# A change to a kernel

A Trainium2 kernel in Tile for eight cores. Each change is traced through the code before it is run; then its result is given, and at the end why.

## The inputs

From the reference program:

~~~python
kernel_name = 'mk_adaln_d2_jaxref_r8_a4f2d6'
~~~

The reference program's inputs, by name, type and shape, before any split over the cores:

~~~text
L0_attn_q: bfloat16 [8, 512, 128]
L0_attn_wq: bfloat16 [128, 128]
L0_attn_wk: bfloat16 [128, 128]
L0_attn_wv: bfloat16 [128, 128]
L0_attn_wo: bfloat16 [128, 128]
L0_ffn_uzman_embeddings: bfloat16 [8, 128]
L0_ffn_W1: bfloat16 [8, 128, 512]
L0_ffn_b1: bfloat16 [8, 512]
L0_ffn_W2: bfloat16 [8, 512, 128]
L0_ffn_b2: bfloat16 [8, 128]
L0_ffn_onbellek_durumu: bfloat16 [8]
L0_c: bfloat16 [8, 128]
L0_wmod: bfloat16 [128, 768]
L1_attn_W_qkv: bfloat16 [384, 128]
L1_ffn_W1: bfloat16 [8, 128, 512]
L1_ffn_b1: bfloat16 [8, 512]
L1_ffn_W2: bfloat16 [8, 512, 128]
L1_ffn_b2: bfloat16 [8, 128]
L1_ffn_Wr: bfloat16 [128, 8]
L1_ffn_br: bfloat16 [8]
L1_c: bfloat16 [8, 128]
L1_wmod: bfloat16 [128, 768]
~~~

## The kernel

This version passes the check below.

~~~python
import concourse.bass as bass
import concourse.tile as tile
from concourse import mybir
from concourse.masks import make_identity
F32 = mybir.dt.float32
BF = mybir.dt.bfloat16
FR = mybir.dt.float32r
AF = mybir.ActivationFunctionType
OP = mybir.AluOpType
AX = mybir.AxisListType
ALL = ("core_a", "core_b", "hbm")
BIG = 1.0e30
def input_shard_spec():
    return {
        "L0_attn_q": (ALL, None, None),
        "L0_c": (ALL, None),
        "L1_c": (ALL, None),
    }
def kernel(tc, ins, outs):
    nc = tc.nc
    V, S, G, T = nc.vector, nc.scalar, nc.gpsimd, nc.tensor
    with (
        tc.sbuf_pool(name="const", bufs=1) as cp,
        tc.sbuf_pool(name="work", bufs=2) as wp,
        tc.sbuf_pool(name="att", bufs=4) as ap,
        tc.sbuf_pool(name="hid", bufs=4) as hp,
        tc.psum_pool(name="pbig", bufs=4) as pbig,
        tc.psum_pool(name="pmid", bufs=2) as pmid,
        tc.psum_pool(name="psml", bufs=2) as psml,
    ):
        def big(shape, dt=F32):
            return pbig.tile(shape, dt, tag="b", name="pb_")
        def mid(shape, dt=F32):
            return pmid.tile(shape, dt, tag="b", name="pm_")
        def sml(shape, dt=F32):
            return psml.tile(shape, dt, tag="b", name="ps_")
        every = cp.tile([128, 2, 8, 256], BF, name="every")
        mine = cp.tile([128, 2, 256], BF, name="mine")
        with tc.manual_schedule():
            cT = cp.tile([128, 2], BF, name="cT")
            for l in range(2):
                S.dma_start(out=cT[:, l:l + 1], in_=ins[f"L{l}_c"][:, :].rearrange("a k -> k a"))
            x0 = cp.tile([128, 4, 128], BF, name="x0")
            nc.sync.dma_start(out=x0[:], in_=ins["L0_attn_q"][0].rearrange("(p j) d -> p j d", j=4))
            wmod = []
            for l in range(2):
                wmod.append(cp.tile([128, 768], BF, name=f"wmod{l}"))
            nc.sync.dma_start(out=wmod[0][:], in_=ins["L0_wmod"][:, :])
            wA = cp.tile([128, 4, 128], BF, name="wA")
            for i, n in enumerate(["wq", "wk", "wv", "wo"]):
                nc.sync.dma_start(out=wA[:, i, :], in_=ins["L0_attn_" + n][:, :])
            W1, W2 = [], []
            for l in range(2):
                W1.append(cp.tile([128, 8, 512], BF, name=f"W1_{l}"))
                W2.append(cp.tile([128, 8, 4, 128], BF, name=f"W2_{l}"))
            def load_w(l, hh):
                es = slice(4 * hh, 4 * hh + 4)
                nc.sync.dma_start(out=W2[l][:, es], in_=ins[f"L{l}_ffn_W2"][es].rearrange("e (p c) d -> p e c d", c=4))
                nc.sync.dma_start(out=W1[l][:, es, :], in_=ins[f"L{l}_ffn_W1"][es].rearrange("e d h -> d e h"))
            b1sb, b2sb = [], []
            for l in range(2):
                b1sb.append(cp.tile([8, 512], BF, name=f"b1sb{l}"))
                b2sb.append(cp.tile([8, 128], BF, name=f"b2sb{l}"))
            emb = cp.tile([8, 128], BF, name="emb")
            onb = cp.tile([128, 8], BF, name="onb")
            brb = cp.tile([128, 8], BF, name="brb")
            wr = cp.tile([128, 8], BF, name="wr")
            wB = cp.tile([128, 3, 128], BF, name="wB")
            load_w(0, 0)
            nc.sync.dma_start(out=wmod[1][:], in_=ins["L1_wmod"][:, :])
            nc.sync.dma_start(out=emb[:], in_=ins["L0_ffn_uzman_embeddings"][:, :])
            nc.sync.dma_start(out=b1sb[0][:], in_=ins["L0_ffn_b1"][:, :])
            nc.sync.dma_start(out=b2sb[0][:], in_=ins["L0_ffn_b2"][:, :])
            nc.sync.dma_start(out=onb[:], in_=ins["L0_ffn_onbellek_durumu"][:].unsqueeze(0).to_broadcast([128, 8]))
            load_w(0, 1)
            nc.sync.dma_start(out=wB[:], in_=ins["L1_attn_W_qkv"].rearrange("(i e) d -> e i d", i=3))
            nc.sync.dma_start(out=b1sb[1][:], in_=ins["L1_ffn_b1"][:, :])
            nc.sync.dma_start(out=b2sb[1][:], in_=ins["L1_ffn_b2"][:, :])
            nc.sync.dma_start(out=brb[:], in_=ins["L1_ffn_br"][:].unsqueeze(0).to_broadcast([128, 8]))
            nc.sync.dma_start(out=wr[:], in_=ins["L1_ffn_Wr"][:, :])
            load_w(1, 0)
            load_w(1, 1)
            eps = cp.tile([128, 1], F32, name="eps")
            V.memset(eps[:], 1e-5)
            dum = cp.tile([128, 1], F32, name="dum")
            S.preload_act_table_set("natural_log_exp_and_others")
            onesb = cp.tile([128, 128], BF, name="onesb")
            V.memset(onesb[:], 1.0)
            onesr = cp.tile([128, 128], FR, name="onesr")
            V.tensor_copy(onesr[:], onesb[:])
            mhalf = cp.tile([128, 4], F32, name="mhalf")
            V.memset(mhalf[:], -0.5)
            half = cp.tile([128, 4], F32, name="half")
            V.memset(half[:], 0.5)
            idf = cp.tile([128, 128], F32, name="idf")
            make_identity(nc, idf[:])
            idb = cp.tile([128, 128], BF, name="idb")
            V.tensor_copy(idb[:], idf[:])
            e1 = cp.tile([128, 2], F32, name="e1m")
            S.activation(e1[:], cT[:], AF.Exp, scale=-1.0)
            G.tensor_scalar(e1[:], e1[:], 1.0, None, OP.add)
            sf = cp.tile([128, 2], F32, name="sf")
            V.reciprocal(e1[:], e1[:])
            G.tensor_tensor(sf[:], cT[:], e1[:], OP.mult)
            sl = cp.tile([128, 2, 2], BF, name="sl")
            G.tensor_copy(sl[:, :, 0], sf[:])
            G.tensor_tensor(sl[:, :, 1], sf[:], sl[:, :, 0], OP.subtract)
            mod = [None, None]
            def modulation(l):
                pm = sml([128, 6, 2])
                for i in range(6):
                    T.matmul(pm[:, i, :], wmod[l][:, i * 128:(i + 1) * 128], sl[:, l, :], start=True, stop=True)
                m = cp.tile([128, 6], F32, name=f"mod{l}")
                V.tensor_reduce(m[:], pm[:], AX.X, OP.add)
                V.tensor_scalar(m[:, 1:6:3], m[:, 1:6:3], 1.0, None, OP.add)
                s2 = cp.tile([128, 2], F32, name=f"s2_{l}")
                gab = cp.tile([128, 2], F32, name=f"gab_{l}")
                g = m[:, 2:6:3]
                V.tensor_scalar(s2[:], g, 0.0, -0.5, OP.is_ge, OP.add)
                V.scalar_tensor_tensor(gab[:], g, -1.0, g, OP.mult, OP.max)
                V.tensor_scalar(gab[:], gab[:], 2.0, 0.5, OP.mult, OP.max)
                V.tensor_tensor(gab[:], gab[:], s2[:], OP.mult)
                mod[l] = (m, gab)
            def stats(x, mv, j):
                st = ap.tile([128, 6], F32, name="st")
                V.bn_stats(st[:], x[:, j, :])
                V.bn_aggr(mv[:, j, :], st[:])
            def rstd_act(mv, rs, js):
                lnv = wp.tile([128, 4], F32, name="lnv")
                S.activation(lnv[:, js], mv[:, js, 1], AF.Ln, bias=eps[:])
                S.activation(rs[:, js], lnv[:, js], AF.Exp, scale=-0.5)
            def rstd_pool(mv, rs, js):
                G.tensor_scalar(rs[:, js], mv[:, js, 1], 1e-5, None, OP.add)
                G.tensor_tensor(rs[:, js], rs[:, js], mhalf[:, js], OP.pow)
            def xnorm_v(xn, x, mv, rs, j):
                V.tensor_scalar(xn[:, j, :], x[:, j, :], mv[:, j, 0:1], rs[:, j:j + 1], OP.subtract, OP.mult)
            def xnorm_s(xn, x, rs, nmr, j):
                S.activation(xn[:, j, :], x[:, j, :], AF.Identity, bias=nmr[:, j:j + 1], scale=rs[:, j:j + 1])
            def nmr_(mv, rs, nmr, js):
                V.scalar_tensor_tensor(nmr[:, js], mv[:, js, 0], -1.0, rs[:, js], OP.mult, OP.mult)
            def lnset(nm):
                return (wp.tile([128, 4, 2], F32, name=nm + "mv"), wp.tile([128, 4], F32, name=nm + "rs"),
                        wp.tile([128, 4], F32, name=nm + "nmr"))
            def prep_b1(l):
                pb = sml([128, 4, 8], BF)
                for c in range(4):
                    T.transpose(pb[:, c, :], b1sb[l][:].rearrange("e (p c) -> e c p", c=4)[:, c, :], idb[0:8, 0:8])
                t = cp.tile([128, 4, 8], F32, name=f"b1T{l}")
                V.tensor_copy(t[:], pb[:])
                return t
            def prep_gb(l):
                dg = cp.tile([128, 128], FR, name=f"dg{l}")
                V.tensor_scalar(dg[:], idf[:], mod[l][1][:, 1:2], None, OP.mult)
                pg = sml([128, 128])
                T.matmul(pg[:], onesr[:], dg[:], start=True, stop=True)
                gbb = cp.tile([128, 128], BF, name=f"gbb{l}")
                V.tensor_copy(gbb[:], pg[:])
                b2g = cp.tile([8, 128], F32 if l else FR, name=f"b2g{l}")
                V.tensor_tensor(b2g[:], b2sb[l][:], pg[0:8, :], OP.mult)
                W2g = cp.tile([128, 8, 4, 128], BF, name=f"W2g{l}")
                for e in range(8):
                    G.tensor_tensor(W2g[:, e], W2[l][:, e], gbb[:].unsqueeze(1).to_broadcast([128, 4, 128]), OP.mult)
                return b2g, W2g
            mv, rs, nmr = lnset("a0")
            for j in range(4):
                stats(x0, mv, j)
            rstd_act(mv, rs, slice(0, 4))
            modulation(0)
            nmr_(mv, rs, nmr, slice(0, 4))
            xn = wp.tile([128, 4, 128], F32, name="xnf")
            for j in (2, 3):
                xnorm_s(xn, x0, rs, nmr, j)
            for j in (0, 1):
                xnorm_v(xn, x0, mv, rs, j)
            m0, gab0 = mod[0]
            pa = sml([128, 128])
            T.matmul(pa[:], wA[:, 0, :], wA[:, 1, :], start=True, stop=True)
            A0 = cp.tile([128, 128], FR, name="A0")
            S.activation(A0[:], pa[:], AF.Copy, scale=8.0 ** -0.5)
            pv = mid([128, 128], BF)
            T.transpose(pv[:], wA[:, 2, :], idb[:])
            wvT0 = cp.tile([128, 128], FR, name="wvT0")
            S.copy(wvT0[:], pv[:])
            pt = sml([128, 4, 128])
            for j in range(4):
                T.transpose(pt[:, j, :], xn[:, j, :], idf[:])
            hT = wp.tile([128, 512], FR, name="hT0")
            hTv = hT[:].rearrange("d (p j) -> d p j", j=4)
            src = pt[:].rearrange("d j p -> d p j")
            V.tensor_scalar(hTv[:, 0:64, :], src[:, 0:64, :], m0[:, 1:2], m0[:, 0:1], OP.mult, OP.add)
            S.activation(hTv[:, 64:128, :], src[:, 64:128, :], AF.Identity, bias=m0[:, 0:1], scale=m0[:, 1:2])
            pg = mid([128, 512])
            for q in range(2):
                T.matmul(pg[:, 256 * q:256 * q + 256], A0[:], hT[:, 256 * q:256 * q + 256], start=True, stop=True)
            GT = wp.tile([128, 512], FR, name="GT0")
            S.copy(GT[:, 0:256], pg[:, 0:256])
            V.tensor_copy(GT[:, 256:512], pg[:, 256:512])
            pS = []
            def score0(i):
                t = big([128, 512])
                T.matmul(t[:], GT[:, 128 * i:128 * i + 128], hT[:], start=True, stop=True)
                pS.append(t)
            score0(0)
            score0(1)
            pv = sml([128, 4, 128])
            for k in range(4):
                T.matmul(pv[:, k, :], hT[:, k * 128:(k + 1) * 128], wvT0[:], start=True, stop=True)
            score0(2)
            wog = cp.tile([128, 128], F32, name="wog")
            V.tensor_scalar(wog[:], wA[:, 3, :], gab0[:, 0:1], None, OP.mult)
            pw = sml([128, 128])
            T.transpose(pw[:], wog[:], idf[:])
            V0 = wp.tile([128, 4, 128], FR, name="V0")
            S.copy(V0[:], pv[:])
            woT = cp.tile([128, 128], F32, name="woT")
            S.copy(woT[:], pw[:])
            P = [None] * 4
            wj = [None] * 4
            Z = [None] * 4
            def soft0(i):
                nm = ap.tile([128, 1], F32, name="nm")
                V.tensor_reduce(nm[:], pS[i][:], AX.X, OP.max, negate=True)
                P[i] = ap.tile([128, 512], FR, name="P0")
                sm = ap.tile([128, 1], F32, name="sm")
                S.activation(P[i][:], pS[i][:], AF.Exp, bias=nm[:], accum_out=sm[:])
                return sm
            def wscale(i, sm):
                rc = ap.tile([128, 1], F32, name="rc")
                V.reciprocal(rc[:], sm[:])
                wj[i] = ap.tile([128, 128], FR, name="wj")
                V.tensor_scalar(wj[i][:], woT[:], rc[:], None, OP.mult)
            def zmat(i, eng):
                pz = mid([128, 4, 128])
                for k in range(4):
                    T.matmul(pz[:, k, :], P[i][:, k * 128:(k + 1) * 128], wj[i][:], start=True, stop=True)
                return pz
            Zt = [wp.tile([128, 4, 2, 128], FR, name="Z") for _ in range(2)]
            def zev(i, pz, eng):
                dst = Zt[i // 2][:, :, i % 2, :]
                if eng == "s":
                    S.copy(dst, pz[:])
                else:
                    V.tensor_copy(dst, pz[:])
            x1 = wp.tile([128, 4, 128], F32, name="x1")
            mvb, rsb, nmrb = lnset("b0")
            def ymat(h):
                py = sml([128, 2, 128])
                for k in range(4):
                    T.matmul(py[:], V0[:, k, :], Zt[h][:, k], start=(k == 0), stop=(k == 3))
                return py
            def x1make(h, py):
                for jj in range(2):
                    j = 2 * h + jj
                    V.tensor_tensor(x1[:, j, :], py[:, jj, :], x0[:, j, :], OP.add)
                    stats(x1, mvb, j)
            b1T = [prep_b1(0), None]
            b2g0, W2g0 = prep_gb(0)
            W2g = [W2g0, None]
            embf = cp.tile([8, 2, 128], F32, name="embf")
            G.tensor_copy(embf[:, 0, :], emb[:])
            esq = cp.tile([8, 128], F32, name="esq")
            en = cp.tile([8, 1], F32, name="en")
            G.tensor_tensor(esq[:], embf[:, 0, :], embf[:, 0, :], OP.mult)
            V.tensor_reduce(en[:], esq[:], AX.X, OP.add)
            G.tensor_tensor(en[:], en[:], half[0:8, 0:1], OP.pow)
            G.tensor_scalar(en[:], en[:], 1e-8, None, OP.add)
            V.reciprocal(en[:], en[:])
            V.tensor_scalar(embf[:, 1, :], embf[:, 0, :], en[:], None, OP.mult)
            pe = sml([128, 2, 8])
            for k in range(2):
                T.transpose(pe[:, k, :], embf[:, k, :], idf[0:8, 0:8])
            rw0 = cp.tile([128, 16], F32, name="rw0")
            V.tensor_copy(rw0[:], pe[:].rearrange("p a b -> p (a b)"))
            onb01 = cp.tile([128, 8], F32, name="onb01")
            V.tensor_scalar(onb01[:], onb[:], 0.1, None, OP.mult)
            s0 = soft0(0)
            s1 = soft0(1)
            wscale(0, s0)
            z0 = zmat(0, None)
            score0(3)
            wscale(1, s1)
            z1 = zmat(1, None)
            s2 = soft0(2)
            zev(0, z0, "s")
            zev(1, z1, "s")
            s3 = soft0(3)
            wscale(2, s2)
            z2 = zmat(2, None)
            wscale(3, s3)
            y0 = ymat(0)
            z3 = zmat(3, None)
            zev(2, z2, "s")
            x1make(0, y0)
            zev(3, z3, "s")
            lo, hi = slice(0, 2), slice(2, 4)
            rstd_act(mvb, rsb, lo)
            y1 = ymat(1)
            S.preload_act_table_set("gelu_and_others")
            xnb = wp.tile([128, 4, 128], F32, name="xnf")
            nmr_(mvb, rsb, nmrb, lo)
            xnorm_s(xnb, x1, rsb, nmrb, 0)
            xnorm_v(xnb, x1, mvb, rsb, 1)
            def moe_T(l, xn, h, hT, hF, engs):
                m = mod[l][0]
                pt = sml([128, 2, 128])
                for jj in range(2):
                    T.transpose(pt[:, jj, :], xn[:, 2 * h + jj, :], idf[:])
                src = pt[:].rearrange("d j p -> d (j p)")
                c = slice(256 * h, 256 * h + 256)
                V.tensor_scalar(hT[:, c], src, m[:, 4:5], m[:, 3:4], OP.mult, OP.add)
                S.activation(hF[:, c], src, AF.Identity, bias=m[:, 3:4], scale=m[:, 4:5])
            def up(l, e, hid, hT, h, plan):
                if h is None:
                    for c in range(4):
                        ph = big([128, 512])
                        T.matmul(ph[:], W1[l][:, e].rearrange("d (p c) -> d c p", c=4)[:, c, :], hT[:], start=True, stop=True)
                        act(l, e, c, hid[:, c, :], ph[:], plan[c])
                else:
                    tk = slice(256 * h, 256 * h + 256)
                    for cc in range(2):
                        ph = big([128, 2, 256])
                        for c in range(2):
                            T.matmul(ph[:, c, :], W1[l][:, e].rearrange("d (p c) -> d c p", c=4)[:, 2 * cc + c, :], hT[:, tk], start=True, stop=True)
                        for c in range(2):
                            act(l, e, 2 * cc + c, hid[:, 2 * cc + c, tk], ph[:, c, :], plan[2 * cc + c])
            def act(l, e, c, dst, src, eng):
                b = b1T[l][:, c, e:e + 1]
                if eng == "s":
                    S.activation(dst, src, AF.Gelu if l == 0 else AF.Relu, bias=b)
                else:
                    V.tensor_scalar(dst, src, b, 0.0, OP.add, OP.max)
            def down(l, e, hid, js):
                po = mid([128, len(js), 128])
                for n, j in enumerate(js):
                    for c in range(4):
                        T.matmul(po[:, n, :], hid[:, c, j * 128:(j + 1) * 128], W2g[l][:, e, c, :], start=(c == 0), stop=(c == 3))
                return po
            hTm = wp.tile([128, 512], BF, name="hTm")
            hF = wp.tile([128, 512], F32, name="hF")
            moe_T(0, xnb, 0, hTm, hF, None)
            hids = {}
            for e in range(2):
                hids[e] = hp.tile([128, 4, 512], BF, name="hid")
            up(0, 0, hids[0], hTm, 0, "ssss")
            x1make(1, y1)
            rstd_pool(mvb, rsb, hi)
            for j in (2, 3):
                xnorm_v(xnb, x1, mvb, rsb, j)
            up(0, 1, hids[1], hTm, 0, "ssss")
            moe_T(0, xnb, 1, hTm, hF, None)
            up(0, 0, hids[0], hTm, 1, "ssss")
            b8 = [128, 4, 8]
            sq = wp.tile([128, 512], BF, name="sq")
            G.tensor_tensor(sq[:], hF[:], hF[:], OP.mult)
            pr = sml([128, 4, 32])
            for j in range(4):
                T.matmul(pr[:, j, 0:16], hF[:, j * 128:(j + 1) * 128], rw0[:], start=True, stop=True)
            up(0, 1, hids[1], hTm, 1, "ssss")
            pn = sml([128, 4])
            for j in range(4):
                T.matmul(pn[:, j:j + 1], sq[:, j * 128:(j + 1) * 128], onesb[:, 0:1], start=True, stop=True)
            nq = wp.tile([128, 4], F32, name="nq")
            V.tensor_copy(nq[:], pn[:])
            G.tensor_tensor(nq[:], nq[:], half[:], OP.pow)
            V.tensor_scalar(nq[:], nq[:], 1e-8, None, OP.add)
            V.reciprocal(nq[:], nq[:])
            r = wp.tile([128, 4, 16], F32, name="r")
            V.tensor_copy(r[:], pr[:, :, 0:16])
            sc = wp.tile(b8, F32, name="sc")
            mn = wp.tile([128, 4], F32, name="mn")
            V.tensor_reduce(mn[:], r[:, :, 0:8], AX.X, OP.min)
            tmp = wp.tile(b8, F32, name="tmp")
            V.tensor_tensor(tmp[:], r[:, :, 0:8], mn[:].unsqueeze(2).to_broadcast(b8), OP.is_equal)
            V.tensor_tensor(sc[:], r[:, :, 8:16], nq[:].unsqueeze(2).to_broadcast(b8), OP.mult)
            V.tensor_tensor(sc[:], sc[:], onb01[:].unsqueeze(1).to_broadcast(b8), OP.add)
            V.scalar_tensor_tensor(sc[:], tmp[:], -BIG, sc[:], OP.mult, OP.add)
            m1 = wp.tile([128, 4], F32, name="m1")
            V.tensor_reduce(m1[:], sc[:], AX.X, OP.max)
            e1 = wp.tile(b8, F32, name="e1")
            V.tensor_tensor(e1[:], sc[:], m1[:].unsqueeze(2).to_broadcast(b8), OP.is_equal)
            V.scalar_tensor_tensor(sc[:], e1[:], -BIG, sc[:], OP.mult, OP.add)
            m2 = wp.tile([128, 4], F32, name="m2")
            V.tensor_reduce(m2[:], sc[:], AX.X, OP.max)
            e2 = wp.tile(b8, F32, name="e2")
            V.tensor_tensor(e2[:], sc[:], m2[:].unsqueeze(2).to_broadcast(b8), OP.is_equal)
            V.tensor_tensor(m1[:], m1[:], m2[:], OP.subtract)
            w1 = wp.tile([128, 4], F32, name="w1")
            S.activation(w1[:], m1[:], AF.Tanh, scale=0.5)
            w2 = wp.tile([128, 4], F32, name="w2")
            V.tensor_scalar(w2[:], w1[:], -0.5, 0.5, OP.mult, OP.add)
            V.tensor_scalar(w1[:], w1[:], 0.5, 0.5, OP.mult, OP.add)
            V.tensor_tensor(e1[:], e1[:], w1[:].unsqueeze(2).to_broadcast(b8), OP.mult)
            V.tensor_tensor(e2[:], e2[:], w2[:].unsqueeze(2).to_broadcast(b8), OP.mult)
            w = wp.tile(b8, F32, name="w")
            V.tensor_tensor(w[:], e1[:], e2[:], OP.add)
            def acc_init(w, cst, x, js, acc):
                pw_ = sml([8, len(js), 128])
                for n, j in enumerate(js):
                    T.transpose(pw_[:, n, :], w[:, j, :], idf[:])
                wT = wp.tile([8, 4, 128], FR, name="wT")
                V.tensor_copy(wT[:, 0:len(js), :], pw_[:])
                pb = sml([128, len(js), 128])
                for n, j in enumerate(js):
                    T.matmul(pb[:, n, :], wT[:, n, :], cst[:], start=True, stop=True)
                V.tensor_tensor(acc[:, js[0]:js[-1] + 1, :], pb[:], x[:, js[0]:js[-1] + 1, :], OP.add)
            def combine(po, w, e, js, acc, out=None):
                for n, j in enumerate(js):
                    V.scalar_tensor_tensor((out or acc)[:, j, :], po[:, n, :], w[:, j, e:e + 1], acc[:, j, :], OP.mult, OP.add)
            acc = wp.tile([128, 4, 128], F32, name="acc0")
            x2 = acc
            J4 = [0, 1, 2, 3]
            mvc, rsc, nmrc = lnset("a1")
            L1 = {}
            def prep_L1_a():
                modulation(1)
            def prep_L1_b():
                b1T[1] = prep_b1(1)
                L1["b2g"], W2g[1] = prep_gb(1)
                pa = sml([128, 128])
                T.matmul(pa[:], wB[:, 0, :], wB[:, 1, :], start=True, stop=True)
                L1["A"] = cp.tile([128, 128], BF, name="A1")
                V.tensor_scalar(L1["A"][:], pa[:], 128.0 ** -0.5, None, OP.mult)
            def prep_L1_c():
                wvg = cp.tile([128, 128], BF, name="wvg")
                V.tensor_scalar(wvg[:], wB[:, 2, :], mod[1][1][:, 0:1], None, OP.mult)
                pv = sml([128, 128], BF)
                T.transpose(pv[:], wvg[:], idb[:])
                L1["wvT"] = cp.tile([128, 128], BF, name="wvT1")
                V.tensor_copy(L1["wvT"][:], pv[:])
                L1["rw"] = cp.tile([128, 8], F32, name="rw1")
                G.tensor_copy(L1["rw"][:], wr[:])
                L1["br"] = cp.tile([128, 8], F32, name="brf")
                G.tensor_copy(L1["br"][:], brb[:])
                rb = cp.tile([128, 4, 8], BF, name="rb")
                V.tensor_scalar(rb[:], b1T[1][:], 0.0, None, OP.max)
                L1["rb"] = rb
            def prep_L1_d():
                pc = sml([128, 8])
                for e in range(8):
                    for c in range(4):
                        T.matmul(pc[:, e:e + 1], W2g[1][:, e, c, :], L1["rb"][:, c, e:e + 1], start=(c == 0), stop=(c == 3))
                cT_ = cp.tile([128, 8], F32, name="cT_")
                V.tensor_copy(cT_[:], pc[:])
                pc2 = sml([8, 128])
                T.transpose(pc2[:], cT_[:], idf[:])
                cE = cp.tile([8, 128], F32, name="cE")
                V.tensor_copy(cE[:], pc2[:])
                cS = cp.tile([8, 128], F32, name="cS")
                V.tensor_tensor(cS[:], cE[:], L1["b2g"][:], OP.add)
                onesf8 = cp.tile([8, 8], F32, name="onesf8")
                G.memset(onesf8[:], 1.0)
                pc3 = sml([8, 128])
                T.matmul(pc3[:], onesf8[:], cS[:], start=True, stop=True)
                L1["Cd"] = cp.tile([8, 128], FR, name="Cd")
                V.tensor_tensor(L1["Cd"][:], pc3[:], cE[:], OP.subtract)
            for e in range(2, 8):
                hids[e] = hp.tile([128, 4, 512], BF, name="hid")
                if e == 2:
                    up(0, 2, hids[2], hTm, None, "ssss")
                    po = down(0, 0, hids[0], J4)
                    acc_init(w, b2g0, x1, J4, acc)
                    combine(po, w, 0, J4, acc)
                else:
                    up(0, e, hids[e], hTm, None, "ssss")
                po = down(0, e - 1, hids[e - 1], J4)
                combine(po, w, e - 1, J4, acc)
                if e == 3:
                    prep_L1_a()
                if e == 4:
                    prep_L1_b()
                if e == 5:
                    prep_L1_c()
            S.preload_act_table_set("natural_log_exp_and_others")
            po = down(0, 7, hids[7], J4)
            for j in J4:
                V.scalar_tensor_tensor(acc[:, j, :], po[:, j, :], w[:, j, 7:8], acc[:, j, :], OP.mult, OP.add)
                stats(x2, mvc, j)
                if j == 1:
                    rstd_act(mvc, rsc, lo)
            rstd_act(mvc, rsc, hi)
            prep_L1_d()
            m1c = mod[1][0]
            xn = wp.tile([128, 4, 128], BF, name="xn1")
            for j in range(2):
                xnorm_v(xn, x2, mvc, rsc, j)
            nmr_(mvc, rsc, nmrc, hi)
            xnorm_s(xn, x2, rsc, nmrc, 2)
            xnorm_v(xn, x2, mvc, rsc, 3)
            hT = wp.tile([128, 512], BF, name="hT1")
            for h in range(2):
                pt = sml([128, 2, 128], BF)
                for jj in range(2):
                    T.transpose(pt[:, jj, :], xn[:, 2 * h + jj, :], idb[:])
                src = pt[:].rearrange("d j p -> d (j p)")
                dst = hT[:, 256 * h:256 * h + 256]
                if h == 0:
                    S.activation(dst, src, AF.Identity, bias=m1c[:, 0:1], scale=m1c[:, 1:2])
                else:
                    V.tensor_scalar(dst, src, m1c[:, 1:2], m1c[:, 0:1], OP.mult, OP.add)
            pg = mid([128, 512])
            for q in range(2):
                T.matmul(pg[:, 256 * q:256 * q + 256], L1["A"][:], hT[:, 256 * q:256 * q + 256], start=True, stop=True)
            GT = wp.tile([128, 512], BF, name="GT1")
            S.copy(GT[:, 0:256], pg[:, 0:256])
            V.tensor_copy(GT[:, 256:512], pg[:, 256:512])
            Va = wp.tile([128, 4, 136], BF, name="V1")
            G.memset(Va[:, :, 128:130], 1.0)
            pv = mid([128, 4, 128])
            for k in range(4):
                T.matmul(pv[:, k, :], hT[:, k * 128:(k + 1) * 128], L1["wvT"][:], start=True, stop=True)
            S.copy(Va[:, :, 0:128], pv[:])
            x3 = wp.tile([128, 4, 128], F32, name="x3")
            mvd, rsd, nmrd = lnset("b1")
            def scores(h):
                dg = wp.tile([128, 2, 128], BF, name="dgm")
                for ii in range(2):
                    i = 2 * h + ii
                    t = big([128, 512])
                    T.matmul(t[:], GT[:, 128 * i:128 * i + 128], hT[:], start=True, stop=True)
                    nm = ap.tile([128, 1], F32, name="nm")
                    V.tensor_reduce(nm[:], t[:], AX.X, OP.max, negate=True)
                    V.tensor_scalar(dg[:, ii, :], idb[:], nm[:], None, OP.mult)
                return dg
            def st_mm(h):
                ts = []
                for kk in range(2):
                    t = big([128, 2, 256])
                    for k in range(2):
                        T.matmul(t[:, k, :], hT[:, (2 * kk + k) * 128:(2 * kk + k + 1) * 128], GT[:, 256 * h:256 * h + 256], start=(k == 0), stop=False)
                    ts.append(t)
                return ts
            def dg_exp(h, dg, ts):
                PT = wp.tile([128, 4, 256], BF, name="PT")
                for kk in range(2):
                    T.matmul(ts[kk][:], onesb[:], dg[:].rearrange("p i q -> p (i q)").unsqueeze(1).to_broadcast([128, 2, 256]), start=False, stop=True)
                    S.activation(PT[:, 2 * kk:2 * kk + 2, :], ts[kk][:], AF.Exp)
                return PT
            def pvm(h, PT):
                po = mid([128, 2, 130])
                for ii in range(2):
                    for k in range(4):
                        T.matmul(po[:, ii, :], PT[:, k, 128 * ii:128 * ii + 128], Va[:, k, 0:130], start=(k == 0), stop=(k == 3))
                for ii in range(2):
                    j = 2 * h + ii
                    rc = ap.tile([128, 1], F32, name="rc")
                    V.reciprocal(rc[:], po[:, ii, 128:129])
                    V.scalar_tensor_tensor(x3[:, j, :], po[:, ii, 0:128], rc[:], x2[:, j, :], OP.mult, OP.add)
                    stats(x3, mvd, j)
            dga = scores(0)
            ta = st_mm(0)
            PTa = dg_exp(0, dga, ta)
            dgb = scores(1)
            tb = st_mm(1)
            pvm(0, PTa)
            PTb = dg_exp(1, dgb, tb)
            rstd_act(mvd, rsd, lo)
            xn = wp.tile([128, 4, 128], F32, name="xnf")
            hTm = wp.tile([128, 512], BF, name="hTm")
            hF = wp.tile([128, 512], F32, name="hF")
            acc = wp.tile([128, 4, 128], F32, name="acc1")
            wl = wp.tile(b8, F32, name="wl")
            def ln_half(h):
                js = slice(2 * h, 2 * h + 2)
                nmr_(mvd, rsd, nmrd, js)
                xnorm_v(xn, x3, mvd, rsd, 2 * h)
                xnorm_s(xn, x3, rsd, nmrd, 2 * h + 1)
                moe_T(1, xn, h, hTm, hF, None)
            def route_half(h):
                js = slice(2 * h, 2 * h + 2)
                b4 = [128, 2, 8]
                pr = sml([128, 2, 32])
                for n in range(2):
                    j = 2 * h + n
                    T.matmul(pr[:, n, 0:8], hF[:, j * 128:(j + 1) * 128], L1["rw"][:], start=True, stop=True)
                lg = wp.tile(b4, F32, name="lg")
                V.tensor_tensor(lg[:], pr[:, :, 0:8], L1["br"][:].unsqueeze(1).to_broadcast(b4), OP.add)
                mx = wp.tile([128, 2], F32, name="mx")
                V.tensor_reduce(mx[:], lg[:], AX.X, OP.max)
                V.tensor_tensor(wl[:, js, :], lg[:], mx[:].unsqueeze(2).to_broadcast(b4), OP.is_equal)
                acc_init(wl, L1["Cd"], x3, [2 * h, 2 * h + 1], acc)
            ln_half(0)
            mv_ = mine[:].rearrange("p h (j d) -> p (h j) d", j=2)
            order = [(h, e) for h in range(2) for e in range(8)]
            prev = None
            for n, (h, e) in enumerate(order):
                hid = hp.tile([128, 4, 512], BF, name="hid")
                up(1, e, hid, hTm, h, "sssv" if e else "ssvv")
                if n == 0:
                    pvm(1, PTb)
                if e == 0:
                    route_half(h)
                if n == 1:
                    rstd_act(mvd, rsd, hi)
                if n == 3:
                    ln_half(1)
                if prev is not None:
                    ph_, pe_, phid = prev
                    js = [2 * ph_, 2 * ph_ + 1]
                    po = down(1, pe_, phid, js)
                    combine(po, wl, pe_, js, acc, mv_ if pe_ == 7 else None)
                prev = (h, e, hid)
            ph_, pe_, phid = prev
            js = [2, 3]
            po = down(1, pe_, phid, js)
            combine(po, wl, pe_, js, acc, mv_)
        with tc.collective(replica_groups=[list(range(8))], shared_outs=[every[:]], sems=2) as cc:
            incs = []
            for h in range(2):
                incs.append(cc.remote_dma_broadcast_einops(every[:, h], mine[:, h], remote_sem=cc.sems[h], repeat="R p f -> S p R f"))
            for h in range(2):
                cc.wait_inc(cc.sems[h], incs[h], acquire=[every[:, h]])
        for h in range(2):
            nc.sync.dma_start(out=outs[0].rearrange("r (p h j) d -> h p r (j d)", j=2, h=2)[h], in_=every[:, h])
~~~

## The check

Each version is built for the chip and then run in the instruction-level simulator with its race detector on. The run must end, and the outputs must be finite and agree with the reference within bounds. A version can fail by a data race, a semaphore race, a deadlock, NaN or inf, wrong values, a read of memory that it has not written, or a refusal by the build. The simulator fills memory that was never written with NaN and refuses most reads of bytes that still belong to an earlier tile. Tile gives a tile its slot at its first write; tiles of one tag take their slots in the order in which the code first writes them, while other ready work may be reordered; a deadlock over slots is found when the kernel is built. The race detector takes semaphore waits and drains, with what follows from them, as order. Queue order serves between TensorE's matmuls and transposes, except in the row-tile case below; on another engine it does not order a compute instruction's write after an earlier compute instruction's read, whatever the distance. It also counts as data races, when nothing orders them, two engines on one PSUM bank and 32-partition quadrant, reads included; two matmuls from different row tiles of one tiling mode into one bank and quadrant; and two Pool instructions in which different Q7 cores both read or both write the same 16 partitions, the cores being counted from each operand's start partition. A wait on an engine's compute instruction covers its earlier compute instructions. Most reads of SBUF or PSUM bytes last written under another tensor's name are refused, padding included.

## Change 1, to the kernel above

~~~diff
--- before.py
+++ after.py
@@ -37,47 +37,43 @@
         every = cp.tile([128, 2, 8, 256], BF, name="every")
         mine = cp.tile([128, 2, 256], BF, name="mine")
         with tc.manual_schedule():
-            cT = cp.tile([128, 2], BF, name="cT")
-            for l in range(2):
-                S.dma_start(out=cT[:, l:l + 1], in_=ins[f"L{l}_c"][:, :].rearrange("a k -> k a"))
+            cT = [cp.tile([128, 1], BF, name=f"cT{l}") for l in range(2)]
             x0 = cp.tile([128, 4, 128], BF, name="x0")
-            nc.sync.dma_start(out=x0[:], in_=ins["L0_attn_q"][0].rearrange("(p j) d -> p j d", j=4))
-            wmod = []
-            for l in range(2):
-                wmod.append(cp.tile([128, 768], BF, name=f"wmod{l}"))
-            nc.sync.dma_start(out=wmod[0][:], in_=ins["L0_wmod"][:, :])
-            wA = cp.tile([128, 4, 128], BF, name="wA")
-            for i, n in enumerate(["wq", "wk", "wv", "wo"]):
-                nc.sync.dma_start(out=wA[:, i, :], in_=ins["L0_attn_" + n][:, :])
-            W1, W2 = [], []
-            for l in range(2):
-                W1.append(cp.tile([128, 8, 512], BF, name=f"W1_{l}"))
-                W2.append(cp.tile([128, 8, 4, 128], BF, name=f"W2_{l}"))
-            def load_w(l, hh):
-                es = slice(4 * hh, 4 * hh + 4)
-                nc.sync.dma_start(out=W2[l][:, es], in_=ins[f"L{l}_ffn_W2"][es].rearrange("e (p c) d -> p e c d", c=4))
-                nc.sync.dma_start(out=W1[l][:, es, :], in_=ins[f"L{l}_ffn_W1"][es].rearrange("e d h -> d e h"))
-            b1sb, b2sb = [], []
-            for l in range(2):
-                b1sb.append(cp.tile([8, 512], BF, name=f"b1sb{l}"))
-                b2sb.append(cp.tile([8, 128], BF, name=f"b2sb{l}"))
+            wmod = [cp.tile([128, 768], BF, name=f"wmod{l}") for l in range(2)]
+            wA = [cp.tile([128, 128], BF, name=f"wA{i}") for i in range(4)]
+            W1 = [cp.tile([128, 8, 512], BF, name=f"W1_{l}") for l in range(2)]
+            W2 = [cp.tile([128, 8, 4, 128], BF, name=f"W2_{l}") for l in range(2)]
+            b1sb = [cp.tile([8, 512], BF, name=f"b1sb{l}") for l in range(2)]
+            b2sb = [cp.tile([8, 128], BF, name=f"b2sb{l}") for l in range(2)]
             emb = cp.tile([8, 128], BF, name="emb")
             onb = cp.tile([128, 8], BF, name="onb")
             brb = cp.tile([128, 8], BF, name="brb")
             wr = cp.tile([128, 8], BF, name="wr")
             wB = cp.tile([128, 3, 128], BF, name="wB")
+            def ld(out, in_):
+                nc.sync.dma_start(out=out, in_=in_)
+            def load_w(l, hh):
+                es = slice(4 * hh, 4 * hh + 4)
+                ld(W2[l][:, es], ins[f"L{l}_ffn_W2"][es].rearrange("e (p c) d -> p e c d", c=4))
+                ld(W1[l][:, es, :], ins[f"L{l}_ffn_W1"][es].rearrange("e d h -> d e h"))
+            ld(cT[0][:], ins["L0_c"][:, :].rearrange("a k -> k a"))
+            ld(x0[:], ins["L0_attn_q"][0].rearrange("(p j) d -> p j d", j=4))
+            ld(wmod[0][:], ins["L0_wmod"][:, :])
+            for i, n in enumerate(["wq", "wk", "wv", "wo"]):
+                ld(wA[i][:], ins["L0_attn_" + n][:, :])
+            ld(emb[:], ins["L0_ffn_uzman_embeddings"][:, :])
+            ld(b1sb[0][:], ins["L0_ffn_b1"][:, :])
+            ld(b2sb[0][:], ins["L0_ffn_b2"][:, :])
+            ld(onb[:], ins["L0_ffn_onbellek_durumu"][:].unsqueeze(0).to_broadcast([128, 8]))
             load_w(0, 0)
-            nc.sync.dma_start(out=wmod[1][:], in_=ins["L1_wmod"][:, :])
-            nc.sync.dma_start(out=emb[:], in_=ins["L0_ffn_uzman_embeddings"][:, :])
-            nc.sync.dma_start(out=b1sb[0][:], in_=ins["L0_ffn_b1"][:, :])
-            nc.sync.dma_start(out=b2sb[0][:], in_=ins["L0_ffn_b2"][:, :])
-            nc.sync.dma_start(out=onb[:], in_=ins["L0_ffn_onbellek_durumu"][:].unsqueeze(0).to_broadcast([128, 8]))
             load_w(0, 1)
-            nc.sync.dma_start(out=wB[:], in_=ins["L1_attn_W_qkv"].rearrange("(i e) d -> e i d", i=3))
-            nc.sync.dma_start(out=b1sb[1][:], in_=ins["L1_ffn_b1"][:, :])
-            nc.sync.dma_start(out=b2sb[1][:], in_=ins["L1_ffn_b2"][:, :])
-            nc.sync.dma_start(out=brb[:], in_=ins["L1_ffn_br"][:].unsqueeze(0).to_broadcast([128, 8]))
-            nc.sync.dma_start(out=wr[:], in_=ins["L1_ffn_Wr"][:, :])
+            ld(cT[1][:], ins["L1_c"][:, :].rearrange("a k -> k a"))
+            ld(wmod[1][:], ins["L1_wmod"][:, :])
+            ld(wB[:], ins["L1_attn_W_qkv"].rearrange("(i e) d -> e i d", i=3))
+            ld(b1sb[1][:], ins["L1_ffn_b1"][:, :])
+            ld(b2sb[1][:], ins["L1_ffn_b2"][:, :])
+            ld(brb[:], ins["L1_ffn_br"][:].unsqueeze(0).to_broadcast([128, 8]))
+            ld(wr[:], ins["L1_ffn_Wr"][:, :])
             load_w(1, 0)
             load_w(1, 1)
             eps = cp.tile([128, 1], F32, name="eps")
@@ -96,23 +92,30 @@
             make_identity(nc, idf[:])
             idb = cp.tile([128, 128], BF, name="idb")
             V.tensor_copy(idb[:], idf[:])
-            e1 = cp.tile([128, 2], F32, name="e1m")
-            S.activation(e1[:], cT[:], AF.Exp, scale=-1.0)
-            G.tensor_scalar(e1[:], e1[:], 1.0, None, OP.add)
-            sf = cp.tile([128, 2], F32, name="sf")
-            V.reciprocal(e1[:], e1[:])
-            G.tensor_tensor(sf[:], cT[:], e1[:], OP.mult)
-            sl = cp.tile([128, 2, 2], BF, name="sl")
-            G.tensor_copy(sl[:, :, 0], sf[:])
-            G.tensor_tensor(sl[:, :, 1], sf[:], sl[:, :, 0], OP.subtract)
             mod = [None, None]
-            def modulation(l):
+            def mod_exp(l):
+                e1 = cp.tile([128, 1], F32, name=f"e1m{l}")
+                S.activation(e1[:], cT[l][:], AF.Exp, scale=-1.0)
+                return e1
+            def mod_sl(l, e1):
+                sf = cp.tile([128, 1], F32, name=f"sf{l}")
+                sl = cp.tile([128, 2], BF, name=f"sl{l}")
+                V.tensor_scalar(e1[:], e1[:], 1.0, None, OP.add)
+                V.reciprocal(e1[:], e1[:])
+                V.tensor_tensor(sf[:], cT[l][:], e1[:], OP.mult)
+                V.tensor_copy(sl[:, 0:1], sf[:])
+                V.tensor_tensor(sl[:, 1:2], sf[:], sl[:, 0:1], OP.subtract)
+                return sl
+            def mod_mm(l, sl):
                 pm = sml([128, 6, 2])
                 for i in range(6):
-                    T.matmul(pm[:, i, :], wmod[l][:, i * 128:(i + 1) * 128], sl[:, l, :], start=True, stop=True)
+                    T.matmul(pm[:, i, :], wmod[l][:, i * 128:(i + 1) * 128], sl[:], start=True, stop=True)
                 m = cp.tile([128, 6], F32, name=f"mod{l}")
                 V.tensor_reduce(m[:], pm[:], AX.X, OP.add)
                 V.tensor_scalar(m[:, 1:6:3], m[:, 1:6:3], 1.0, None, OP.add)
+                mod[l] = [m, None]
+            def mod_g(l):
+                m = mod[l][0]
                 s2 = cp.tile([128, 2], F32, name=f"s2_{l}")
                 gab = cp.tile([128, 2], F32, name=f"gab_{l}")
                 g = m[:, 2:6:3]
@@ -120,7 +123,7 @@
                 V.scalar_tensor_tensor(gab[:], g, -1.0, g, OP.mult, OP.max)
                 V.tensor_scalar(gab[:], gab[:], 2.0, 0.5, OP.mult, OP.max)
                 V.tensor_tensor(gab[:], gab[:], s2[:], OP.mult)
-                mod[l] = (m, gab)
+                mod[l][1] = gab
             def stats(x, mv, j):
                 st = ap.tile([128, 6], F32, name="st")
                 V.bn_stats(st[:], x[:, j, :])
@@ -148,72 +151,109 @@
                 t = cp.tile([128, 4, 8], F32, name=f"b1T{l}")
                 V.tensor_copy(t[:], pb[:])
                 return t
-            def prep_gb(l):
+            b2g, W2g = [None, None], [None, None]
+            def prep_gb(l, eng):
                 dg = cp.tile([128, 128], FR, name=f"dg{l}")
-                V.tensor_scalar(dg[:], idf[:], mod[l][1][:, 1:2], None, OP.mult)
+                if eng == "s":
+                    S.activation(dg[:], idf[:], AF.Copy, scale=mod[l][1][:, 1:2])
+                else:
+                    V.tensor_scalar(dg[:], idf[:], mod[l][1][:, 1:2], None, OP.mult)
                 pg = sml([128, 128])
                 T.matmul(pg[:], onesr[:], dg[:], start=True, stop=True)
                 gbb = cp.tile([128, 128], BF, name=f"gbb{l}")
-                V.tensor_copy(gbb[:], pg[:])
-                b2g = cp.tile([8, 128], F32 if l else FR, name=f"b2g{l}")
-                V.tensor_tensor(b2g[:], b2sb[l][:], pg[0:8, :], OP.mult)
-                W2g = cp.tile([128, 8, 4, 128], BF, name=f"W2g{l}")
-                for e in range(8):
-                    G.tensor_tensor(W2g[:, e], W2[l][:, e], gbb[:].unsqueeze(1).to_broadcast([128, 4, 128]), OP.mult)
-                return b2g, W2g
+                (S.copy if eng == "s" else V.tensor_copy)(gbb[:], pg[:])
+                b2g[l] = cp.tile([8, 128], F32 if l else FR, name=f"b2g{l}")
+                V.tensor_tensor(b2g[l][:], b2sb[l][:], pg[0:8, :], OP.mult)
+                W2g[l] = cp.tile([128, 8, 4, 128], BF, name=f"W2g{l}")
+                return gbb
+            def w2scale(l, gbb, es):
+                for e in es:
+                    G.tensor_tensor(W2g[l][:, e], W2[l][:, e], gbb[:].unsqueeze(1).to_broadcast([128, 4, 128]), OP.mult)
+            def prep_router0():
+                embf = cp.tile([8, 2, 128], F32, name="embf")
+                G.tensor_copy(embf[:, 0, :], emb[:])
+                esq = cp.tile([8, 128], F32, name="esq")
+                en = cp.tile([8, 1], F32, name="en")
+                G.tensor_tensor(esq[:], embf[:, 0, :], embf[:, 0, :], OP.mult)
+                V.tensor_reduce(en[:], esq[:], AX.X, OP.add)
+                G.tensor_tensor(en[:], en[:], half[0:8, 0:1], OP.pow)
+                G.tensor_scalar(en[:], en[:], 1e-8, None, OP.add)
+                V.reciprocal(en[:], en[:])
+                G.tensor_scalar(embf[:, 1, :], embf[:, 0, :], en[:], None, OP.mult)
+                pe = sml([128, 2, 8])
+                for k in range(2):
+                    T.transpose(pe[:, k, :], embf[:, k, :], idf[0:8, 0:8])
+                rw0 = cp.tile([128, 16], F32, name="rw0")
+                V.tensor_copy(rw0[:], pe[:].rearrange("p a b -> p (a b)"))
+                onb01 = cp.tile([128, 8], F32, name="onb01")
+                G.tensor_scalar(onb01[:], onb[:], 0.1, None, OP.mult)
+                return rw0, onb01
             mv, rs, nmr = lnset("a0")
+            e1 = mod_exp(0)
             for j in range(4):
                 stats(x0, mv, j)
+                if j == 1:
+                    sl = mod_sl(0, e1)
             rstd_act(mv, rs, slice(0, 4))
-            modulation(0)
+            pa = sml([128, 128])
+            T.matmul(pa[:], wA[0][:], wA[1][:], start=True, stop=True)
             nmr_(mv, rs, nmr, slice(0, 4))
             xn = wp.tile([128, 4, 128], F32, name="xnf")
-            for j in (2, 3):
-                xnorm_s(xn, x0, rs, nmr, j)
             for j in (0, 1):
                 xnorm_v(xn, x0, mv, rs, j)
-            m0, gab0 = mod[0]
-            pa = sml([128, 128])
-            T.matmul(pa[:], wA[:, 0, :], wA[:, 1, :], start=True, stop=True)
+            xnorm_s(xn, x0, rs, nmr, 2)
+            xnorm_s(xn, x0, rs, nmr, 3)
+            mod_mm(0, sl)
+            m0 = mod[0][0]
             A0 = cp.tile([128, 128], FR, name="A0")
             S.activation(A0[:], pa[:], AF.Copy, scale=8.0 ** -0.5)
-            pv = mid([128, 128], BF)
-            T.transpose(pv[:], wA[:, 2, :], idb[:])
+            hT = wp.tile([128, 512], FR, name="hT0")
+            for h in range(2):
+                pt = mid([128, 2, 128])
+                for jj in range(2):
+                    T.transpose(pt[:, jj, :], xn[:, 2 * h + jj, :], idf[:])
+                src = pt[:].rearrange("d j p -> d (j p)")
+                dst = hT[:, 256 * h:256 * h + 256]
+                if h == 0:
+                    V.tensor_scalar(dst, src, m0[:, 1:2], m0[:, 0:1], OP.mult, OP.add)
+                else:
+                    S.activation(dst, src, AF.Identity, bias=m0[:, 0:1], scale=m0[:, 1:2])
+            pv = sml([128, 128], BF)
+            T.transpose(pv[:], wA[2][:], idb[:])
             wvT0 = cp.tile([128, 128], FR, name="wvT0")
-            S.copy(wvT0[:], pv[:])
-            pt = sml([128, 4, 128])
-            for j in range(4):
-                T.transpose(pt[:, j, :], xn[:, j, :], idf[:])
-            hT = wp.tile([128, 512], FR, name="hT0")
-            hTv = hT[:].rearrange("d (p j) -> d p j", j=4)
-            src = pt[:].rearrange("d j p -> d p j")
-            V.tensor_scalar(hTv[:, 0:64, :], src[:, 0:64, :], m0[:, 1:2], m0[:, 0:1], OP.mult, OP.add)
-            S.activation(hTv[:, 64:128, :], src[:, 64:128, :], AF.Identity, bias=m0[:, 0:1], scale=m0[:, 1:2])
-            pg = mid([128, 512])
+            V.tensor_copy(wvT0[:], pv[:])
+            mod_g(0)
+            gab0 = mod[0][1]
+            GT = wp.tile([128, 512], FR, name="GT0")
+            hTq = hT[:].rearrange("d (j p) -> d p j", j=4)
+            pgs = []
             for q in range(2):
-                T.matmul(pg[:, 256 * q:256 * q + 256], A0[:], hT[:, 256 * q:256 * q + 256], start=True, stop=True)
-            GT = wp.tile([128, 512], FR, name="GT0")
-            S.copy(GT[:, 0:256], pg[:, 0:256])
-            V.tensor_copy(GT[:, 256:512], pg[:, 256:512])
+                pg = mid([128, 256])
+                T.matmul(pg[:], A0[:], hTq[:, 64 * q:64 * q + 64, :], start=True, stop=True)
+                pgs.append(pg)
+            S.copy(GT[:, 0:256], pgs[0][:])
+            V.tensor_copy(GT[:, 256:512], pgs[1][:])
             pS = []
             def score0(i):
                 t = big([128, 512])
                 T.matmul(t[:], GT[:, 128 * i:128 * i + 128], hT[:], start=True, stop=True)
                 pS.append(t)
+            pv = mid([128, 4, 128])
+            for k in range(2):
+                T.matmul(pv[:, k, :], hT[:, k * 128:(k + 1) * 128], wvT0[:], start=True, stop=True)
             score0(0)
             score0(1)
-            pv = sml([128, 4, 128])
-            for k in range(4):
+            for k in range(2, 4):
                 T.matmul(pv[:, k, :], hT[:, k * 128:(k + 1) * 128], wvT0[:], start=True, stop=True)
             score0(2)
             wog = cp.tile([128, 128], F32, name="wog")
-            V.tensor_scalar(wog[:], wA[:, 3, :], gab0[:, 0:1], None, OP.mult)
+            S.activation(wog[:], wA[3][:], AF.Copy, scale=gab0[:, 0:1])
             pw = sml([128, 128])
             T.transpose(pw[:], wog[:], idf[:])
             V0 = wp.tile([128, 4, 128], FR, name="V0")
-            S.copy(V0[:], pv[:])
             woT = cp.tile([128, 128], F32, name="woT")
             S.copy(woT[:], pw[:])
+            gbb0 = prep_gb(0, "s")
             P = [None] * 4
             wj = [None] * 4
             Z = [None] * 4
@@ -253,28 +293,12 @@
                     j = 2 * h + jj
                     V.tensor_tensor(x1[:, j, :], py[:, jj, :], x0[:, j, :], OP.add)
                     stats(x1, mvb, j)
+            s0 = soft0(0)
+            S.copy(V0[:], pv[:])
+            s1 = soft0(1)
+            rw0, onb01 = prep_router0()
+            w2scale(0, gbb0, range(0, 6))
             b1T = [prep_b1(0), None]
-            b2g0, W2g0 = prep_gb(0)
-            W2g = [W2g0, None]
-            embf = cp.tile([8, 2, 128], F32, name="embf")
-            G.tensor_copy(embf[:, 0, :], emb[:])
-            esq = cp.tile([8, 128], F32, name="esq")
-            en = cp.tile([8, 1], F32, name="en")
-            G.tensor_tensor(esq[:], embf[:, 0, :], embf[:, 0, :], OP.mult)
-            V.tensor_reduce(en[:], esq[:], AX.X, OP.add)
-            G.tensor_tensor(en[:], en[:], half[0:8, 0:1], OP.pow)
-            G.tensor_scalar(en[:], en[:], 1e-8, None, OP.add)
-            V.reciprocal(en[:], en[:])
-            V.tensor_scalar(embf[:, 1, :], embf[:, 0, :], en[:], None, OP.mult)
-            pe = sml([128, 2, 8])
-            for k in range(2):
-                T.transpose(pe[:, k, :], embf[:, k, :], idf[0:8, 0:8])
-            rw0 = cp.tile([128, 16], F32, name="rw0")
-            V.tensor_copy(rw0[:], pe[:].rearrange("p a b -> p (a b)"))
-            onb01 = cp.tile([128, 8], F32, name="onb01")
-            V.tensor_scalar(onb01[:], onb[:], 0.1, None, OP.mult)
-            s0 = soft0(0)
-            s1 = soft0(1)
             wscale(0, s0)
             z0 = zmat(0, None)
             score0(3)
@@ -295,6 +319,7 @@
             lo, hi = slice(0, 2), slice(2, 4)
             rstd_act(mvb, rsb, lo)
             y1 = ymat(1)
+            e1_1 = mod_exp(1)
             S.preload_act_table_set("gelu_and_others")
             xnb = wp.tile([128, 4, 128], F32, name="xnf")
             nmr_(mvb, rsb, nmrb, lo)
@@ -344,6 +369,7 @@
             up(0, 0, hids[0], hTm, 0, "ssss")
             x1make(1, y1)
             rstd_pool(mvb, rsb, hi)
+            w2scale(0, gbb0, (6, 7))
             for j in (2, 3):
                 xnorm_v(xnb, x1, mvb, rsb, j)
             up(0, 1, hids[1], hTm, 0, "ssss")
@@ -351,7 +377,7 @@
             up(0, 0, hids[0], hTm, 1, "ssss")
             b8 = [128, 4, 8]
             sq = wp.tile([128, 512], BF, name="sq")
-            G.tensor_tensor(sq[:], hF[:], hF[:], OP.mult)
+            V.tensor_tensor(sq[:], hF[:], hF[:], OP.mult)
             pr = sml([128, 4, 32])
             for j in range(4):
                 T.matmul(pr[:, j, 0:16], hF[:, j * 128:(j + 1) * 128], rw0[:], start=True, stop=True)
@@ -412,10 +438,12 @@
             mvc, rsc, nmrc = lnset("a1")
             L1 = {}
             def prep_L1_a():
-                modulation(1)
+                mod_mm(1, mod_sl(1, e1_1))
+                mod_g(1)
             def prep_L1_b():
                 b1T[1] = prep_b1(1)
-                L1["b2g"], W2g[1] = prep_gb(1)
+                gbb1 = prep_gb(1, "v")
+                w2scale(1, gbb1, range(8))
                 pa = sml([128, 128])
                 T.matmul(pa[:], wB[:, 0, :], wB[:, 1, :], start=True, stop=True)
                 L1["A"] = cp.tile([128, 128], BF, name="A1")
@@ -446,7 +474,7 @@
                 cE = cp.tile([8, 128], F32, name="cE")
                 V.tensor_copy(cE[:], pc2[:])
                 cS = cp.tile([8, 128], F32, name="cS")
-                V.tensor_tensor(cS[:], cE[:], L1["b2g"][:], OP.add)
+                V.tensor_tensor(cS[:], cE[:], b2g[1][:], OP.add)
                 onesf8 = cp.tile([8, 8], F32, name="onesf8")
                 G.memset(onesf8[:], 1.0)
                 pc3 = sml([8, 128])
@@ -458,7 +486,7 @@
                 if e == 2:
                     up(0, 2, hids[2], hTm, None, "ssss")
                     po = down(0, 0, hids[0], J4)
-                    acc_init(w, b2g0, x1, J4, acc)
+                    acc_init(w, b2g[0], x1, J4, acc)
                     combine(po, w, 0, J4, acc)
                 else:
                     up(0, e, hids[e], hTm, None, "ssss")
~~~

### Trace

1. Hunks in order.
- Loads: `cT` and `wA` become one tile each per item, issued through `ld` on sync in a new order; the Scalar-queue `cT` loads go.
- `modulation` and the inline SiLU code ahead of it are split into `mod_exp`, `mod_sl`, `mod_mm`, `mod_g`; SiLU arithmetic moves from Pool to Vector.
- `prep_gb` gains `eng`; `w2scale` and `prep_router0` become functions; `b2g`, `W2g` become lists.
- Layer-0 attention: `hT` columns go from (p j) to (j p); `hTq` feeds the `pg` matmuls; `pt`, `pg`, `pv` use the pmid tag (2 slots); `wvT0`'s `pv` uses psml (2 slots).
- `soft0(0)` and `soft0(1)` now precede the router prep; `w2scale(0, gbb0, (6, 7))` comes later; `mod_exp(1)` precedes the gelu preload; `sq` moves to Vector.
- The layer-1 preps call the new functions.

2. Loads and names. `cT[0][:]`, `cT[1][:]`, `wA[0..3]` are each written by one `ld`; readers are `mod_exp`, `mod_sl`, the `pa` matmul, the `wvT0` transpose and `wog`. Every old `wA[:, i, :]` reader is replaced. `W2g[0]` is made in `prep_gb(0, "s")` and written for e=0..5, then 6 and 7, well before `down(0, 6)`. `b2g[1]` is read in `prep_L1_d`, after `prep_L1_b`. Tile tracks these cross-engine dependencies. No unwritten read appears here.

3. Rebinding. Is the first `e1`, later replaced by `e1 = wp.tile(b8...)`, still needed? Layer 1 uses `e1_1`, and `mod_sl` takes its tile as an argument; the tile names are `e1m0` and `e1m1`. `mod[l] = [m, None]` is filled by `mod_g`; `gab0 = mod[0][1]` follows `mod_g(0)`. Bound correctly.

4. Column order of `hT`. Do queries and keys stay matched? `dst = hT[:, 256*h:...]` puts token 4p+j at column 128j+p. `hTq` = "d (j p) -> d p j", so `hTq[:, 0:64, :]` enumerates p=0..63 with j inside: columns 0,128,256,384,1,..., tokens 0,1,2,3,4. Thus `GT` is in natural token order, 256 columns per half, as before. `score0(i)` takes natural queries 128i..128i+127 against keys in (j p) order. Row max and row sum do not depend on key order. `zmat` block k has keys with j=k; `pv[:, k, :]` uses `hT[:, k*128:(k+1)*128]`, the same keys. `ymat` contracts key against key over k=0..3. Its output partition d, block i, still lands on `x0[:, j, :]` with query block i=j. The permutation cancels, so the values agree.

5. Moving operand of that matmul. `hTq[:, 64q:64q+64, :]` is [128, 64, 4] with element steps 1 and 128, float32r; the output `pg[:]` is [128, 256]. Free counts are 256 and 256. Partitions come from dim 0 and offsets stay within 512 elements. The Trainium skill does not say that a float32r moving operand must be contiguous, nor that ranks must match; earlier float32r matmuls all stream contiguous rows. This is a new form; its acceptance by the build stays open, with no printed line refusing it.

6. pmid slots, two. First writes: pt0→slot 0, pt1→1, pg0 after Vector evacuates pt0, pg1 after Scalar evacuates pt1, pv after `S.copy(GT[:, 0:256], pgs[0][:])`, z0 after the Vector GT copy, z1 after `S.copy(V0[:], pv[:])`, z2 after `zev(0)`. Scalar runs hT half 1, GT copy, wog, woT, dg, gbb, exp 0, V0, exp 1. Exp 0 needs score 0, which TensorE issues after `pv` k=0,1 and both GT halves. Nothing in that chain needs z0. No cycle.

7. psml slots, two. Order: pa, pm, pv(wvT), pw, pg(gb), pe, pb(b1), y0, y1. Releases: pa by A0; pm by the Vector reduce; pv by the wvT0 copy; pw by woT; pg by `gbb` and `b2g`; pe by `rw0`; pb by the b1T copy. TensorE's pe transposes wait on Pool's embf, which waits on Vector's `en` reciprocal, which follows only the two row maxima; these need scores 0 and 1, issued earlier. Vector's `rw0` then waits on TensorE, whose preceding queue is complete by then. The chain is acyclic.

8. `pv` accumulation. k=0,1 are written, then two scores in other banks, then k=2,3, all `start=True`. A later start clears bits over the bank but not data, per the Trainium skill's PSUM page; each column block is written once. Values survive.

9. Bank sharing. Can `S.copy` of `gbb` and Vector's `b2g` read `pg` together in quadrant 0? They are different engines on one tensor's bank. Tile serializes same-bank pairs of two engines within a tensor, which orders the two reads. `pgs[0]` and `pgs[1]` are separate tiles in separate banks; hT's halves likewise.

10. New engine operands. `S.activation(..., AF.Copy, scale=mod[l][1][:, 1:2])` uses a [128,1] pointer scale; ScalarE takes scale as immediate or pointer, per the Trainium skill's ScalarE page, and no bias is given. Whether Copy's special operand handling limits a pointer scale is not stated. `G.tensor_scalar(embf[:, 1, :], ..., en[:], ...)` reads only SBUF on 8 partitions starting at 0, all on core 0. `onb01` on Pool is SBUF to SBUF with an immediate. `V.tensor_tensor(sq...)` has both inputs at partition 0. No Pool instruction touches PSUM.

11. Tables. `mod_exp(0)` follows the `natural_log_exp` preload; `e1_1` precedes the gelu preload in Scalar order. Copy is filler in every set. The right set is active at each.

12. Pool order. `rstd_pool(hi)` follows six `w2scale` products, which need only `gbb0` and loads. Products 6 and 7 come after `rstd_pool`. Vector's `xnorm_v` waits on `rsb`, and Pool waits on no later Vector work. Space: the new small tiles add tens of bytes per partition and four `wA` tiles equal the old one.

13. Forecast. No ordering, slot or value fault is found. The riskiest access is the strided float32r `hTq` read; its order is closed by the "d (j p) -> d p j" rearrangement giving natural tokens, and the remaining doubt is a build refusal there or at the pointer-scaled Copy. A pass is expected.

Verdict before the run: it passes the check (chance of passing: 72 in 100).

### Result

The version passed the check.

## Why change 1 passed

A near version deadlocked:

~~~text
concourse.bass_interp.DeadlockException: Deadlock detected!
Tile ps__276 (needed by I-277, InstMatmult from kernel.py::162) is waiting for a slot of tag 'b' of pool 'psml' (bufs=2); all of that tag's slots are held by ps__259, ps__272.
If the tiles on a line above must be live at the same time, raise bufs= for their tag or give some of them another tag.
Core 0, ins I-279, InstTensorCopy from kernel.py::164 deadlocked waiting for instruction I-277, InstMatmult from kernel.py::162 to complete in instruction I-279
Core 0, ins I-281, InstTensorTensor from kernel.py::166 deadlocked waiting for instruction I-279, InstTensorCopy from kernel.py::164 to complete in instruction I-281
[cut]
~~~

From that version to this one:

~~~diff
--- before.py
+++ after.py
@@ -239,5 +239,5 @@
                 T.matmul(t[:], GT[:, 128 * i:128 * i + 128], hT[:], start=True, stop=True)
                 pS.append(t)
-            pv = sml([128, 4, 128])
+            pv = mid([128, 4, 128])
             for k in range(2):
                 T.matmul(pv[:, k, :], hT[:, k * 128:(k + 1) * 128], wvT0[:], start=True, stop=True)
@@ -251,8 +251,8 @@
             pw = sml([128, 128])
             T.transpose(pw[:], wog[:], idf[:])
-            gbb0 = prep_gb(0, "s")
             V0 = wp.tile([128, 4, 128], FR, name="V0")
             woT = cp.tile([128, 128], F32, name="woT")
             S.copy(woT[:], pw[:])
+            gbb0 = prep_gb(0, "s")
             P = [None] * 4
             wj = [None] * 4
~~~

The place most likely to break was psml tag `b`, with two slots. In the near version, the value tile `pv = sml([128, 4, 128])` and `pw` are the holders ps__259 and ps__272, since the releases of the earlier psml tiles stand ahead of this wait. The gate tile `pg` inside `prep_gb(0, "s")` is ps__276, needed by matmul I-277, which is line 162 of the kernel.

Both holders are released on Scalar: `pv` by `S.copy(V0[:], pv[:])` after `soft0(0)`, and `pw` by `S.copy(woT[:], pw[:])`. In the near version both come after the `gbb` copy, I-279, which waits on I-277. I-277 waits for a slot that only those later copies free, so the wait closes on itself. I-281, the `b2g` product, waits on I-279.

This version removes both links. `pv = mid([128, 4, 128])` leaves psml to `pw` and `pg`, and `prep_gb` after `S.copy(woT[:], pw[:])` frees `pw` ahead of the `gbb` copy. Either edit alone would likely suffice (not run). Moving `pv` to pmid stays safe: its slot follows `S.copy(GT[:, 0:256], pgs[0][:])`, and z1 waits for the V0 copy, which needs no z tile.

The rule, from the message and the check: when all slots of its tag are held, a tile waits at its first write until an earlier holder is released.

The trace in hindsight. The forecast was right. Steps 6 and 7 decided it, with the pmid and psml release lists; step 6 puts "woT, dg, gbb" in that Scalar order, though step 7 never set that order against `pg`'s slot.

Step 6 is false in "and both GT halves": `score0(0)` reads only `GT[:, 0:128]`, from the Scalar copy. Step 7 is false in "follows only the two row maxima": the `b2g` product and the `en` reduction also precede that reciprocal on Vector. Neither makes a cycle. Step 12 is off in "add tens of bytes": before padding, the eight split `cT`, `e1m`, `sf` and `sl` tiles hold the same 28 bytes per partition as the four they replace, and padded to 32 bytes each they add 128; nothing turns on it.

The build accepted the strided `hTq` operand and the pointer-scaled Copy, the two doubts of steps 5 and 10; the chip stays unsettled.

To carry over. When an edit adds a PSUM tile to a two-slot tag, find the instruction that frees each current holder and check that at least one of them does not stand behind the new tile's own evacuation on the same engine.
